# A change to a kernel

A Trainium2 kernel in Tile for eight cores. Each change is traced through the code before it is run; then its result is given, and at the end why.

## The inputs

From the reference program:

~~~python
kernel_name = 'mk_metaformer_d1_conv_nhwc128_9d13c5'
~~~

The reference program's inputs, by name, type and shape, before any split over the cores:

~~~text
x: bfloat16 [4, 256, 128, 128]
L0_conv_wq: bfloat16 [256, 256]
L0_conv_wk: bfloat16 [256, 256]
L0_conv_wv: bfloat16 [256, 256]
L0_conv_wo: bfloat16 [256, 256]
L0_conv_rq: bfloat16 [16, 16, 128, 128]
L0_conv_rk: bfloat16 [16, 16, 128, 128]
L0_conv_rv: bfloat16 [16, 16, 128, 128]
L0_conv_Gq: bfloat16 [16, 1, 1, 1]
L0_conv_Gk: bfloat16 [16, 1, 1, 1]
L0_conv_Gv1: bfloat16 [16, 1, 1, 1]
L0_conv_Gv2: bfloat16 [16, 1, 1, 1]
L0_ffn_gate_w: bfloat16 [64, 128]
L0_ffn_gate_b: bfloat16 [64]
L0_ffn_weight1: bfloat16 [64, 129, 512]
L0_ffn_weight2: bfloat16 [64, 513, 128]
~~~

## The kernel

This version passes the check below. Parts that the changes do not touch are left out, as marked.

~~~python
import concourse.bass as bass
from concourse import mybir
from concourse.masks import make_identity
dt = mybir.dt
AF = mybir.ActivationFunctionType
ALU = mybir.AluOpType
AX = mybir.AxisListType
GROUPS = [list(range(8))]
CORES = ("core_a", "core_b", "hbm")
def input_shard_spec():
    return {
        "x": (None, None, CORES, None),
        "L0_conv_rq": (None, CORES, None, None),
        "L0_conv_rk": (None, CORES, None, None),
        "L0_conv_rv": (None, CORES, None, None),
        "L0_conv_Gq": (CORES, None, None, None),
        "L0_conv_Gk": (CORES, None, None, None),
        "L0_ffn_weight1": (CORES, None, None),
        "L0_ffn_weight2": (CORES, None, None),
    }
def kernel(tc, ins, outs):
    nc = tc.nc
# ... lines 23 to 25 left out
    ACT, DVE, POOL, PE, SP = nc.scalar, nc.vector, nc.gpsimd, nc.tensor, nc.sync
    QK = 2 * 32 * 1024
    VV = 128 * 384
    SLOT = QK + VV
    snd = [nc.dram_tensor(f"snd{n}", [8, SLOT], bf16) for n in range(8)]
    rcv = [nc.dram_tensor(f"rcv{n}", [8, SLOT], bf16) for n in range(8)]
    abd = [nc.dram_tensor(f"abd{k}", [8, 128, 512], bf16) for k in range(8)]
    crd = [nc.dram_tensor(f"crd{n}", [8, 128, 20], f32) for n in range(4)]
    ord_ = [nc.dram_tensor(f"ord{n}", [8, 8, 128], f32) for n in range(4)]
    def coll(stream, out_ap, in_ap, rearrange=None, repeat=None, ns=15000):
        with tc.collective(replica_groups=GROUPS, shared_outs=[out_ap], sems=1, stream=stream) as cc:
            (recv,) = cc.sems
            inc = cc.remote_dma_broadcast_einops(out_ap, in_ap, remote_sem=recv, rearrange=rearrange, repeat=repeat)
            cc.wait_inc(recv, inc, acquire=[out_ap], expected_ns=ns)
    from contextlib import ExitStack
    top = ExitStack()
    cst = top.enter_context(tc.sbuf_pool(name="cst", bufs=1))
    ident = cst.tile([128, 128], bf16, name="ident")
# ... lines 44 to 47 left out
    wk = main.enter_context(tc.sbuf_pool(name="wk", bufs=1))
    ps = main.enter_context(tc.psum_pool(name="ps", bufs=1))
    def WK(tag, bufs, shape, dtype):
        return wk.tile(shape, dtype, tag=tag, bufs=bufs, name=tag)
    def SM(shape, dtype, name):
        return wk.tile(shape, dtype, tag="sm_" + name, bufs=1 if name == "st" else 2, name=name)
    def MISC(shape, dtype, name):
        return ps.tile(shape, dtype, tag="misc", bufs=2, name=name)
    def ACC(name):
        return ps.tile([128, 512], f32, tag="acc", bufs=2, name=name)
    def XT(u):
        n, gb = u // 2, u % 2
        xt = WK("xt", 1, [128, 2, 8, 128], bf16)
        SP.dma_start(xt[:], x[n, :, 8 * gb:8 * gb + 8, :].rearrange("(k p) g j -> p k g j", p=128)
                     if False else x[n, :, :, :].rearrange("(k p) g j -> p k g j", p=128)[:, :, 8 * gb:8 * gb + 8, :])
        return xt
    xts = {0: XT(0)}
    wT = {}
    for nm in ("wq", "wk", "wv", "wo"):
        raw = WK("tt", 1, [128, 2, 256], bf16) if nm in ("wq", "wv") else WK("xr", 1, [128, 2, 256], bf16)
        SP.dma_start(raw[:], ins["L0_conv_" + nm][:, :].rearrange("(m p) c -> p m c", p=128))
        wt = cst.tile([128, 2, 256], bf16, name=nm + "T")
        for kh in range(2):
            pt = MISC([128, 2, 128], bf16, "pt")
            for m in range(2):
                PE.transpose(pt[:, m, :], raw[:, m, kh * 128:(kh + 1) * 128], ident[:])
            DVE.tensor_copy(wt[:, kh, :], pt[:].rearrange("p a b -> p (a b)"))
        wT[nm] = wt
    gv1 = cst.tile([128, 16], f32, name="gv1")
    gv1b = cst.tile([128, 16], bf16, name="gv1b")
    SP.dma_start(gv1b[:], ins["L0_conv_Gv1"][:, :, :, :].rearrange("a b c d -> (a b c d)").partition_broadcast(128))
    DVE.tensor_copy(gv1[:], gv1b[:])
    vs = big.tile([128, 8, 8, 48], bf16, name="vs")
    POOL.memset(vs[:, :, :, 16:32], 0.0)
    def ln_params(st, rows, eps, neg):
        m2 = SM([128, rows], f32, f"m2{rows}")
        df = SM([128, rows], f32, f"df{rows}")
        var = SM([128, rows], f32, f"var{rows}")
        rs = SM([128, rows], f32, f"rs{rows}")
        DVE.tensor_tensor(m2[:], st[:, :, 1], st[:, :, 4], ALU.add)
        DVE.tensor_tensor(df[:], st[:, :, 1], st[:, :, 4], ALU.subtract)
        DVE.tensor_tensor(var[:], st[:, :, 2], st[:, :, 5], ALU.add)
        DVE.tensor_tensor(df[:], df[:], df[:], ALU.mult)
        DVE.tensor_scalar(df[:], df[:], 0.25, eps, op0=ALU.mult, op1=ALU.add)
        DVE.scalar_tensor_tensor(var[:], var[:], 1.0 / 128, df[:], op0=ALU.mult, op1=ALU.add)
        ACT.activation(rs[:], var[:], AF.Ln)
        ACT.activation(rs[:], rs[:], AF.Exp, scale=-0.5)
        if neg:
            DVE.scalar_tensor_tensor(m2[:], m2[:], -0.5, rs[:], op0=ALU.mult, op1=ALU.mult)
        else:
            DVE.tensor_scalar(m2[:], m2[:], 0.5, None, op0=ALU.mult)
        return m2, rs
    def pre(u):
        n, gb = u // 2, u % 2
        xt = xts[u]
        v3 = xt[:].rearrange("p k g j -> p (k g) j")
        st = SM([128, 16, 6], f32, "st16")
        for r in range(16):
            DVE.bn_stats(st[:, r, :], v3[:, r, :])
            if r % 4 == 3:
                yield
        mean, rs = ln_params(st, 16, 1e-6, False)
        yield
        for r in range(16):
            DVE.tensor_scalar(v3[:, r, :], v3[:, r, :], mean[:, r:r + 1], rs[:, r:r + 1], op0=ALU.subtract, op1=ALU.mult)
            if r % 4 == 3:
                yield
        for m in range(2):
            for qk in range(2):
                qs = WK("qs", 2, [128, 4, 8, 32], bf16)
                wt = wT["wq" if qk == 0 else "wk"]
                for ck in range(2):
                    pq = MISC([128, 4, 4, 32], f32, "pq")
                    for kh in range(2):
                        PE.matmul(pq[:].rearrange("p a b c -> p (a b c)"), wt[:, kh, m * 128:(m + 1) * 128],
                                  xt[:, kh, 4 * ck:4 * ck + 4, :].rearrange("p a b -> p (a b)"), start=kh == 0, stop=kh == 1)
                    ACT.activation(qs[:, :, 4 * ck:4 * ck + 4, :], pq[:].rearrange("p g a b -> p a g b"), AF.Copy)
                    if ck == 1:
                        d = snd[u][4 * m:4 * m + 4, qk * 32768:(qk + 1) * 32768].rearrange("d (c f) -> d c f", c=32)
                        ACT.dma_start(d, qs[:].rearrange("p a b c -> p (a b c)"))
                    yield
        for g2 in range(4):
            pv = MISC([128, 2, 256], f32, "pv")
            for gg in range(2):
                for kh in range(2):
                    PE.matmul(pv[:, gg, :], xt[:, kh, 2 * g2 + gg, :], wT["wv"][:, kh, :], start=kh == 0, stop=kh == 1)
            for gg in range(2):
                o = vs[:, :, 2 * g2 + gg, :].rearrange("w d (h c) -> w d h c", c=16)[:, :, 0:3:2, :]
                i0 = pv[:, gg, :].rearrange("w (d h c) -> w d h c", d=8, h=2)
                i1 = gv1[:].rearrange("w (d h) -> w d h", h=2).unsqueeze(3).to_broadcast([128, 8, 2, 16])
                DVE.tensor_tensor(o, i0, i1, ALU.mult)
            yield
        POOL.dma_start(snd[u][:, QK:].rearrange("d (w f) -> w d f", w=128), vs[:].rearrange("w d g c -> w d (g c)"))
        coll("qkv", rcv[u][:, :].flatten(), snd[u][:, :].flatten(), rearrange="R (S c) -> S (R c)")
        yield
    def run(g):
        for _ in g:
            pass
    run(pre(0))
    xts[1] = XT(1)
    gsc_b = cst.tile([128, 2], bf16, name="gsc_b")
    gsc = cst.tile([128, 2], f32, name="gsc")
    for blk in range(8):
        g = ins["L0_conv_Gq"] if blk % 2 == 0 else ins["L0_conv_Gk"]
        ACT.dma_start(gsc_b[16 * blk:16 * blk + 16, :], g[:, :, :, :].rearrange("a b c d -> (a b c d)").partition_broadcast(16))
    DVE.tensor_copy(gsc[:], gsc_b[:])
    Tb = []
    for k in range(2):
        t1 = big.tile([128, 4, 4, 8, 32], bf16, tag=f"T1_{k}", bufs=1, name=f"T1_{k}")
        t2 = big.tile([128, 2, 2, 4, 8, 32], bf16, tag=f"T2_{k}", bufs=1, name=f"T2_{k}")
# ... lines 158 to 160 left out
    Rh = [big.tile([128, 2, 32, 128], bf16, tag=f"R{h}", bufs=1, name=f"R{h}") for h in range(2)]
    for h in range(2):
        for rt in range(2):
# ... lines 164 to 171 left out
    for h in range(2):
        DVE.tensor_scalar(Rh[h][:], Rh[h][:], gsc[:, h:h + 1], None, op0=ALU.mult)
    run(pre(1))
    xts[2] = XT(2)
    gv2b = cst.tile([128, 1], bf16, name="gv2b")
    gv2 = cst.tile([128, 1], f32, name="gv2")
    ACT.dma_start(gv2b[:], ins["L0_conv_Gv2"][:, 0, 0, :].unsqueeze(1).to_broadcast([16, 8, 1]))
    DVE.tensor_copy(gv2[:], gv2b[:])
    rvT = big.tile([128, 128, 48], bf16, name="rvT")
    POOL.memset(rvT[:, :, 16:32], 0.0)
    for h in range(2):
        rvr = WK("tt", 1, [128, 16, 128], bf16)
        ACT.dma_start(
            rvr[:].rearrange("p a b -> p (a b)"),
            ins["L0_conv_rv"][:, h, :, :].rearrange("c (jh jl) w -> c jh (jl w)", jh=8),
        )
# ... lines 188 to 198 left out
    gwT = cst.tile([128, 64], bf16, name="gwT")
    gwr = cst.tile([64, 128], bf16, name="gwr")
# ... lines 201 to 204 left out
    gbb = cst.tile([128, 1], bf16, name="gbb")
    gb_ = cst.tile([128, 1], f32, name="gb_")
# ... lines 207 to 209 left out
    pm16 = cst.tile([128, 1], f32, name="pm16")
    POOL.memset(pm16[0:64, :], 0.0)
    POOL.memset(pm16[64:128, :], 16.0)
    vts, K1s, Es, ABs, lgs = {}, {}, {}, {}, {}
    def load_v(u):
        vt = big.tile([128, 8, 8, 48], bf16, tag="vt", bufs=1, name="vt")
        SP.dma_start(vt[:].rearrange("w s g c -> w s (g c)"), rcv[u][:, QK:].rearrange("s (w f) -> w s f", w=128))
        vts[u] = vt
    def loads(k):
        u, h = k // 2, k % 2
        rq = rcv[u][:, :QK].rearrange("s (k c f) -> s k c f", k=2, c=32)
        T1, T2 = Tb[k % 2]
        K1 = big.tile([128, 8, 128], bf16, tag="K1", bufs=2, name="K1")
        K1r = WK("K1r", 1, [128, 4, 8, 32], bf16)
        SP.dma_start(K1r[:].rearrange("p a b c -> p (a b c)"), rq[:, 1, 16 * h:16 * h + 16, :])
        K1s[k] = (K1, K1r)
        for i in range(8):
            SP.dma_start(
                T1[16 * i:16 * i + 16, i % 4, :, :, :].rearrange("p a b c -> p (a b c)"), rq[i, 0, 16 * h:16 * h + 16, :])
        for rt in range(2):
            for jin in range(2):
                for qk in range(2):
                    p0 = 64 * rt + 32 * jin + 16 * qk
                    for jp in range(2):
                        f0 = (2 * jp + jin) * 256
                        SP.dma_start(
                            T2[p0:p0 + 16, jp, jin, :, :, :].rearrange("p i g j -> p i (g j)"),
                            rq[4 * rt:4 * rt + 4, qk, 16 * h:16 * h + 16, f0:f0 + 256].rearrange("i c f -> c i f"),
                        )
    def k1copy(k):
        K1, K1r = K1s[k]
        DVE.tensor_copy(K1[:].rearrange("p g (a b) -> p a g b", a=4), K1r[:])
    nbs = {}
    def scores(k, jgb):
        h = k % 2
        T1, T2 = Tb[k % 2]
        K1 = K1s[k][0]
        if jgb == 0:
            Es[k] = big.tile([128, 8, 2, 16, 32], bf16, tag="E", bufs=3, name="E")
            nbs[k] = SM([128, 1], f32, "nb")
        E, nb = Es[k], nbs[k]
        sc = ps.tile([128, 2, 512], f32, tag="sc", bufs=2, name="sc")
        for g in range(8):
            for rt in range(2):
                r0 = 64 * rt
                PE.matmul(
                    sc[:, rt, :].rearrange("w (a b i g) -> w a b i g", a=4, b=4, i=4)[:, :, :, :, g],
                    K1[r0:r0 + 64, g, :],
                    T1[r0:r0 + 64, :, :, g, 4 * jgb:4 * jgb + 4].rearrange("p i a b -> p a b i"),
                    start=g == 0, stop=False, skip_group_check=True,
                )
        for jp in range(2):
            for jg in range(4):
                for rt in range(2):
                    r0 = 64 * rt
                    PE.matmul(
                        sc[:, rt, :].rearrange("w (a b i) -> w a b i", a=4, b=4)[:, 2 * jp:2 * jp + 2, jg, :],
                        Rh[h][r0:r0 + 64, jp, 4 * jgb + jg, :],
                        T2[r0:r0 + 64, jp, :, :, :, 4 * jgb + jg].rearrange("p a i g -> p a (i g)"),
                        start=False, stop=jp == 1 and jg == 3, skip_group_check=True,
                    )
        if jgb == 0:
            mx = SM([128, 1], f32, "mx")
            DVE.tensor_reduce(mx[:], sc[:].rearrange("w a b -> w (a b)"), axis=AX.X, op=ALU.max)
            DVE.tensor_scalar(nb[:], mx[:], -1.0 / 16, 12.0, op0=ALU.mult, op1=ALU.add)
        ACT.activation(E[:, jgb, :, :, :].rearrange("w a b c -> w (a b c)"), sc[:].rearrange("w a b -> w (a b)"),
                       AF.Exp, bias=nb[:], scale=1.0 / 16)
    def znorm(k):
        E = Es[k]
        rz = SM([128, 2, 32], f32, "rz")
        rzb = SM([128, 2, 32], bf16, "rzb")
        for rt in range(2):
            pz = ACC("pz")
            for jgb in range(8):
                PE.matmul(pz[:], ident[:], E[:, jgb, rt, :, :].rearrange("w a b -> w (a b)"), start=jgb == 0, stop=jgb == 7)
            DVE.tensor_reduce(rz[:, rt, :], pz[:].rearrange("w (a i) -> w i a", a=16), axis=AX.X, op=ALU.add)
        DVE.reciprocal(rz[:], rz[:])
        DVE.tensor_copy(rzb[:], rz[:])
        for rt in range(2):
            DVE.tensor_tensor(E[:, :, rt, :, :], E[:, :, rt, :, :],
                              rzb[:, rt, :].unsqueeze(1).unsqueeze(1).to_broadcast([128, 8, 16, 32]), ALU.mult)
    def ab_tile(u, q):
        vt = vts[u]
        E2 = (Es[2 * u], Es[2 * u + 1])
        if q == 0:
            ABs[u] = WK("ab", 1, [128, 8, 512], bf16)
        AB = ABs[u]
# ... lines 297 to 314 left out
        else:
            jc = q - 4
            pb = ACC("pb")
            for h in range(2):
                for jl in range(8):
                    jg = 8 * jc + jl
                    for jq in range(4):
# ... lines 322 to 327 left out
                        )
            ABC(AB[:, :, 256:512].rearrange("p i (j g) -> p i j g", g=8)[:, :, 8 * jc:8 * jc + 8, :],
                pb[:].rearrange("p (j i g) -> p i j g", j=8, i=8))
        if q == 7:
            coll("ab", abd[u][:, :, :], AB[:], rearrange="R P S F -> S R P F", ns=12000)
    abc_n = [0]
    def ABC(o, i):
        abc_n[0] += 1
        if abc_n[0] % 2:
            ACT.activation(o, i, AF.Copy)
        else:
            DVE.tensor_copy(o, i)
    txq = []
    outq = []
    def tx_piece(n, gb, m, gh, tb):
        tr = WK("tr", 2, [128, 8, 4, 128], bf16)
        coll("t", tr[:], tb[:, 4 * gh:4 * gh + 4, :], repeat="R p g j -> S p R g j")
        ov = out[n, m * 128:(m + 1) * 128, :, :].rearrange("p (r q) j -> p r q j", r=8)[:, :, 8 * gb + 4 * gh:8 * gb + 4 * gh + 4, :]
        outq.append((ov, tr))
    def tx():
        if txq:
            tx_piece(*txq.pop(0))
        if len(outq) > 1 or (outq and not txq):
            ov, tr = outq.pop(0)
            SP.dma_start(ov, tr[:])
    def post(u):
        n, gb = u // 2, u % 2
        if gb == 0:
            lgs[n] = big.tile([128, 2048], f32, tag="lg", bufs=1, name="lg")
        lg = lgs[n]
        def ldx(m):
            xr = WK("xr", 1, [128, 8, 128], bf16)
            SP.dma_start(xr[:], x[n, m * 128:(m + 1) * 128, 8 * gb:8 * gb + 8, :])
            return xr
        xr = ldx(0)
        ABr = WK("ab", 1, [128, 2, 4, 512], bf16)
        for k in range(2):
            for s4 in range(4):
                SP.dma_start(ABr[32 * s4:32 * s4 + 32, k, :, :],
                             abd[u][4 * k + s4, :, :].rearrange("(t c) f -> c t f", t=4))
        yield
        def wo(m, gh, tt, tb, st):
            pw = MISC([128, 4, 128], f32, "pw")
            PE.matmul(pw[:].rearrange("p a b -> p (a b)"), ident[:], xr[:, 4 * gh:4 * gh + 4, :].rearrange("p a b -> p (a b)"),
                      start=True, stop=False)
            for k in range(2):
                PE.matmul(pw[:], wT["wo"][:, k, m * 128:(m + 1) * 128], ABr[:, k, :, gh * 128:(gh + 1) * 128], start=False, stop=False)
            for k in range(2):
                PE.matmul(
                    pw[:].rearrange("p g (q j) -> p g q j", q=4), wT["wo"][:, k, m * 128:(m + 1) * 128],
                    ABr[:, k, :, 256:512].rearrange("p q (j g) -> p g q j", g=8)[:, 4 * gh:4 * gh + 4, :, :],
                    start=False, stop=k == 1)
            ACT.activation(tt[:, 4 * gh:4 * gh + 4, :], pw[:], AF.Copy)
            ACT.activation(tb[:, 4 * gh:4 * gh + 4, :], pw[:], AF.Copy)
            for r in range(4):
                DVE.bn_stats(st[:, 4 * gh + r, :], pw[:, r, :])
        def apply(m, tt, tb, st):
            nm, rs = ln_params(st, 8, 1e-5, True)
            ln = WK("ln", 2, [128, 8, 128], bf16)
            for r in range(8):
                ACT.activation(ln[:, r, :], tt[:, r, :], AF.Identity, scale=rs[:, r:r + 1], bias=nm[:, r:r + 1])
            for gh in range(2):
                txq.append((n, gb, m, gh, tb))
            return ln
        def gate(m, gq, ln):
            lT = WK("lT", 1, [128, 512], bf16)
            pt = MISC([128, 4, 128], bf16, "pt")
            for a in range(4):
                PE.transpose(pt[:, a, :], ln[:, 4 * gq + a, :], ident[:])
            DVE.tensor_copy(lT[:], pt[:].rearrange("p a b -> p (a b)"))
            return lT
        def gate2(m, gq, lT):
            pl = MISC([128, 512], f32, "pl")
            PE.matmul(pl[64 * m:64 * m + 64, :], gwT[:], lT[:], start=True, stop=True, tile_position=(0, 64 * m))
            c0 = gb * 1024 + gq * 512
            ACT.activation(lg[64 * m:64 * m + 64, c0:c0 + 512], pl[64 * m:64 * m + 64, :], AF.Identity, bias=gb_[64 * m:64 * m + 64, :])
        def bufs_():
            return (WK("tt", 1, [128, 8, 128], f32), WK("tb", 2, [128, 8, 128], bf16), SM([128, 8, 6], f32, "st8"))
        b0 = bufs_()
        wo(0, 0, *b0)
        yield
        wo(0, 1, *b0)
        xr = ldx(1)
        yield
        ln0 = apply(0, *b0)
        yield
        b1 = bufs_()
        wo(1, 0, *b1)
        yield
        wo(1, 1, *b1)
        yield
        ln1 = apply(1, *b1)
        lT = gate(0, 0, ln0)
        yield
        gate2(0, 0, lT)
        lT = gate(0, 1, ln0)
        yield
        gate2(0, 1, lT)
        lT = gate(1, 0, ln1)
        yield
        gate2(1, 0, lT)
        lT = gate(1, 1, ln1)
        yield
        gate2(1, 1, lT)
        yield
    def cand(n):
        lg = lgs[n]
        meta = SM([128, 20], f32, "meta")
        ix = SM([128, 8], dt.uint32, "ix")
        DVE.max(meta[:, 0:8], lg[:])
        DVE.max_index(ix[:], meta[:, 0:8], lg[:])
        ng = SM([128, 1], f32, "ng")
        DVE.tensor_scalar(ng[:], meta[:, 0:1], -1.0, None, op0=ALU.mult)
        se = SM([128, 2], f32, "se")
        for z in range(2):
            junk = WK("qs", 2, [128, 1024], bf16)
            ACT.activation(junk[:], lg[:, 1024 * z:1024 * z + 1024], AF.Exp, bias=ng[:], accum_out=se[:, z:z + 1])
        DVE.tensor_tensor(meta[:, 16:17], se[:, 0:1], se[:, 1:2], ALU.add)
        lo = SM([128, 8], dt.uint32, "lo")
        hi = SM([128, 8], dt.uint32, "hi")
        DVE.tensor_scalar(lo[:], ix[:], 127, None, op0=ALU.bitwise_and)
        DVE.tensor_scalar(hi[:], ix[:], 7, None, op0=ALU.logical_shift_right)
        lof = SM([128, 8], f32, "lof")
        hif = SM([128, 8], f32, "hif")
        DVE.tensor_copy(lof[:], lo[:])
        DVE.tensor_copy(hif[:], hi[:])
        tmp = SM([128, 8], f32, "tmp")
        DVE.tensor_scalar(tmp[:], pm16[:].to_broadcast([128, 8]), 1024.0, None, op0=ALU.mult)
        DVE.tensor_tensor(tmp[:], tmp[:], hif[:], ALU.add)
        DVE.scalar_tensor_tensor(meta[:, 8:16], lof[:], 128.0, tmp[:], op0=ALU.mult, op1=ALU.add)
        DVE.memset(meta[:, 17:20], 0.0)
        coll("cand", crd[n][:, :, :], meta[:], repeat="R p f -> S R p f", ns=8000)
    io = cst.tile([128, 128], f32, name="io")
    POOL.iota(io[:], [[1, 128]], base=0, channel_multiplier=0, allow_small_or_imprecise_dtypes=True)
    toks = cst.tile([128, 4, 4], f32, name="toks")
    prob = cst.tile([128, 4, 4], f32, name="prob")
    lms = {}
    def cand_load(n):
        lm = W[n]["lm"]
        for hf in range(2):
            SP.dma_start(lm[64 * hf:64 * hf + 64, :, :], crd[n][:, :, :].rearrange("r (m e) f -> e (r m) f", m=2))
# ... lines 469 to 496 left out
    W = {}
    def ffn_weights():
        i1, i2 = ins["L0_ffn_weight1"], ins["L0_ffn_weight2"]
        w1 = big.tile([128, 8, 512], bf16, tag="T1_0", bufs=1, name="w1")
        w2 = big.tile([128, 8, 4, 128], bf16, tag="T2_0", bufs=1, name="w2")
        w1b = big.tile([1, 8, 640], bf16, tag="R0", bufs=1, name="w1b")
        SP.dma_start(w1[:], i1[:, 0:128, :].rearrange("e d h -> d e h"))
        for e in range(8):
            SP.dma_start(w2[:, e, :, :], i2[e, 0:512, :].rearrange("(c p) o -> p c o", p=128))
        SP.dma_start(w1b[:, :, 0:512], i1[:, 128:129, :].rearrange("e d h -> d e h"))
        SP.dma_start(w1b[:, :, 512:640], i2[:, 512:513, :].rearrange("e d o -> d e o"))
        W.update(w1=w1, w2=w2, w1b=w1b)
    ones = cst.tile([1, 1], bf16, name="ones")
    DVE.memset(ones[:], 1.0)
    onec = cst.tile([128, 1], bf16, name="onec")
    DVE.memset(onec[:], 1.0)
    pmask = cst.tile([128, 8], bf16, name="pmask")
    pid = nc.vector.partition_id()
    eall = ident[:, 0:64]
    pm2 = cst.tile([128, 64], bf16, name="pm2")
    DVE.tensor_tensor(pm2[:], ident[:, 0:64], ident[:, 64:128], ALU.add)
    DVE.tensor_copy(pmask[:], pm2[:, bass.ds(pid * 8, 8)])
    F = {}
    def fbuf(n):
        return big.tile([128, 4096], bf16, tag="T1_1" if n % 2 == 0 else "T2_1", bufs=1, name=f"fb{n}")
    def consts():
        c = big.tile([128, 8192], bf16, tag="R1", bufs=1, name="fc")
        for n in range(4):
            o = 384 + 1664 * n
            W[n] = dict(
                lm=c[:, o:o + 640].bitcast(f32).rearrange("p (a b) -> p a b", b=20),
                Lc=c[:, o + 640:o + 896].bitcast(f32), Tk=c[:, o + 896:o + 1152].bitcast(f32),
                osb=c[:, o + 1152:o + 1408].bitcast(f32), o8=c[0:8, o + 1408:o + 1664].bitcast(f32))
        idf = c[:, 0:256].bitcast(f32)
        make_identity(nc, idf)
        tri = c[:, 256:384]
        POOL.memset(tri, 1.0)
        POOL.affine_select(tri, tri, pattern=[[1, 128]], compare_op=ALU.is_gt, fill=0.0, base=0, channel_multiplier=-1)
        W.update(idf=idf, tri=tri)
    def rows_of(n):
        return out[:, :, :, :].rearrange("n o i j -> (n o i) j")
# ... lines 538 to 540 left out
        F[n] = dict(fb=fb, Tr=Tr)
# ... lines 542 to 564 left out
        F[n].update(eq=eq, sii=sii)
    def f1b(n):
        fb, Tr = F[n]["fb"], F[n]["Tr"]
        st = SM([128, 4, 6], f32, "st4")
        for c in range(4):
            DVE.bn_stats(st[:, c, :], Tr[:, c, :])
        mean, rs = ln_params(st, 4, 1e-5, False)
# ... lines 572 to 582 left out
        w1, w2, w1b = W["w1"], W["w2"], W["w1b"]
# ... lines 584 to 593 left out
        po = ACC("po")
# ... lines 595 to 606 left out
    def f2(n):
# ... lines 608 to 614 left out
        pr = ACC("pr")
# ... lines 616 to 620 left out
        for d in range(4):
            POOL.indirect_dma_start(
                out=rows_of(n), out_offset=bass.IndirectOffsetOnAxis(ap=sii[:, d:d + 1], axis=0),
                in_=orow[:, d, :], in_offset=None, bounds_check=131071, oob_is_err=False)
    E_ = mybir.EngineType
    with tc.manual_schedule(engines={E_.PE, E_.Activation, E_.DVE, E_.SP, E_.Pool}):
        def step(g, c=1):
            for _ in range(c):
                if g is not None:
                    next(g, None)
        load_v(0)
        loads(0)
        k1copy(0)
        loads(1)
        k1copy(1)
        pr = po = None
        for k in range(16):
            u, h = k // 2, k % 2
            for jgb in range(8):
                scores(k, jgb)
                if jgb == 1 and k > 0:
                    znorm(k - 1)
                if h == 0:
                    if u > 0 and 3 <= jgb <= 6:
                        ab_tile(u - 1, 2 * jgb - 6)
                        ab_tile(u - 1, 2 * jgb - 5)
                    if jgb == 0 and u + 2 < 8:
                        pr = pre(u + 2)
                    if jgb in (0, 2):
                        step(po, 1)
                    if jgb in (1, 3, 4, 5):
                        step(po, 1)
                    if jgb == 6:
                        run(po) if po is not None else None
                        po = None
                    if jgb in (3, 4, 5, 6):
                        step(pr, 2)
                    if jgb == 7:
                        step(pr, 2)
                        if u > 0:
                            load_v(u)
                else:
                    if jgb < 4:
                        step(pr, 2)
                    elif jgb < 6:
                        step(pr, 2)
                    if jgb == 6:
                        run(pr) if pr is not None else None
                        pr = None
                    if jgb == 4 and u >= 3 and u % 2 == 1:
                        cand((u - 3) // 2)
                    if k == 15 and jgb == 0:
                        ffn_weights()
                    if jgb == 5 and u > 0:
                        po = post(u - 1)
                        step(po)
                    if jgb in (6, 7):
                        step(po)
                    if jgb == 7 and u + 3 < 8:
                        xts[u + 3] = XT(u + 3)
                if jgb % 4 == 2:
                    tx()
            if k + 2 < 16:
                loads(k + 2)
                k1copy(k + 2)
        run(po)
        znorm(15)
        while txq or outq:
            tx()
        consts()
        for n in range(3):
            cand_load(n)
        for q in range(8):
            ab_tile(7, q)
        po = post(7)
        step(po)
# ... lines 697 to 700 left out
        run(po)
        while txq or outq:
            tx()
        cand(3)
        f2(0)
# ... lines 706 to 718 left out
~~~

## The check

Each version is built for the chip and then run in the instruction-level simulator with its race detector on. The run must end, and the outputs must be finite and agree with the reference within bounds. A version can fail by a data race, a semaphore race, a deadlock, NaN or inf, wrong values, a read of memory that it has not written, or a refusal by the build. The simulator fills memory that was never written with NaN and refuses most reads of bytes that still belong to an earlier tile. Tile gives a tile its slot at its first write; tiles of one tag take their slots in the order in which the code first writes them, while other ready work may be reordered; a deadlock over slots is found when the kernel is built.

## Change 1, to the kernel above

~~~diff
--- before.py
+++ after.py
@@ -29,13 +29,13 @@
     SLOT = QK + VV
     snd = [nc.dram_tensor(f"snd{n}", [8, SLOT], bf16) for n in range(8)]
     rcv = [nc.dram_tensor(f"rcv{n}", [8, SLOT], bf16) for n in range(8)]
-    abd = [nc.dram_tensor(f"abd{k}", [8, 128, 512], bf16) for k in range(8)]
+    abd = [nc.dram_tensor(f"abd{k}", [4, 8, 32, 512], bf16) for k in range(8)]
     crd = [nc.dram_tensor(f"crd{n}", [8, 128, 20], f32) for n in range(4)]
     ord_ = [nc.dram_tensor(f"ord{n}", [8, 8, 128], f32) for n in range(4)]
-    def coll(stream, out_ap, in_ap, rearrange=None, repeat=None, ns=15000):
+    def coll(stream, out_ap, in_ap, rearrange=None, repeat=None, ns=15000, sizes=None):
         with tc.collective(replica_groups=GROUPS, shared_outs=[out_ap], sems=1, stream=stream) as cc:
             (recv,) = cc.sems
-            inc = cc.remote_dma_broadcast_einops(out_ap, in_ap, remote_sem=recv, rearrange=rearrange, repeat=repeat)
+            inc = cc.remote_dma_broadcast_einops(out_ap, in_ap, remote_sem=recv, rearrange=rearrange, repeat=repeat, sizes=sizes)
             cc.wait_inc(recv, inc, acquire=[out_ap], expected_ns=ns)
     from contextlib import ExitStack
     top = ExitStack()
@@ -55,23 +55,27 @@
         return ps.tile(shape, dtype, tag="misc", bufs=2, name=name)
     def ACC(name):
         return ps.tile([128, 512], f32, tag="acc", bufs=2, name=name)
-    def XT(u):
+    def XT(u, eng=None):
         n, gb = u // 2, u % 2
-        xt = WK("xt", 1, [128, 2, 8, 128], bf16)
-        SP.dma_start(xt[:], x[n, :, 8 * gb:8 * gb + 8, :].rearrange("(k p) g j -> p k g j", p=128)
-                     if False else x[n, :, :, :].rearrange("(k p) g j -> p k g j", p=128)[:, :, 8 * gb:8 * gb + 8, :])
+        xt = WK("xt", 2, [128, 2, 8, 128], bf16)
+        (eng or ACT).dma_start(xt[:], x[n, :, :, :].rearrange("(k p) g j -> p k g j", p=128)[:, :, 8 * gb:8 * gb + 8, :])
         return xt
-    xts = {0: XT(0)}
+    xts = {0: XT(0, SP)}
     wT = {}
     for nm in ("wq", "wk", "wv", "wo"):
-        raw = WK("tt", 1, [128, 2, 256], bf16) if nm in ("wq", "wv") else WK("xr", 1, [128, 2, 256], bf16)
+        raw = WK("qs", 2, [128, 2, 256], bf16)
         SP.dma_start(raw[:], ins["L0_conv_" + nm][:, :].rearrange("(m p) c -> p m c", p=128))
         wt = cst.tile([128, 2, 256], bf16, name=nm + "T")
         for kh in range(2):
             pt = MISC([128, 2, 128], bf16, "pt")
             for m in range(2):
                 PE.transpose(pt[:, m, :], raw[:, m, kh * 128:(kh + 1) * 128], ident[:])
-            DVE.tensor_copy(wt[:, kh, :], pt[:].rearrange("p a b -> p (a b)"))
+            if nm in ("wq", "wk"):
+                for m in range(2):
+                    DVE.tensor_copy(wt[:, kh, m * 128:(m + 1) * 128].rearrange("p (h d c) -> p h d c", h=2, d=4),
+                                    pt[:, m, :].rearrange("p (d h c) -> p h d c", d=4, h=2))
+            else:
+                DVE.tensor_copy(wt[:, kh, :], pt[:].rearrange("p a b -> p (a b)"))
         wT[nm] = wt
     gv1 = cst.tile([128, 16], f32, name="gv1")
     gv1b = cst.tile([128, 16], bf16, name="gv1b")
@@ -97,54 +101,66 @@
         else:
             DVE.tensor_scalar(m2[:], m2[:], 0.5, None, op0=ALU.mult)
         return m2, rs
-    def pre(u):
-        n, gb = u // 2, u % 2
+    PS = {}
+    def pre_stats(u, part):
+        v3 = xts[u][:].rearrange("p k g j -> p (k g) j")
+        if part == 0:
+            PS[u] = dict(st=SM([128, 16, 6], f32, "st16"))
+        st = PS[u]["st"]
+        for r in range(8 * part, 8 * part + 8):
+            DVE.bn_stats(st[:, r, :], v3[:, r, :])
+        if part == 1:
+            PS[u]["mr"] = ln_params(st, 16, 1e-6, False)
+    def pre_apply(u, part):
+        v3 = xts[u][:].rearrange("p k g j -> p (k g) j")
+        mean, rs = PS[u]["mr"]
+        for r in range(8 * part, 8 * part + 8):
+            DVE.tensor_scalar(v3[:, r, :], v3[:, r, :], mean[:, r:r + 1], rs[:, r:r + 1], op0=ALU.subtract, op1=ALU.mult)
+    def pre_conv(u, idx):
+        m, qk, ck = idx // 4, idx // 2 % 2, idx % 2
         xt = xts[u]
-        v3 = xt[:].rearrange("p k g j -> p (k g) j")
-        st = SM([128, 16, 6], f32, "st16")
-        for r in range(16):
-            DVE.bn_stats(st[:, r, :], v3[:, r, :])
-            if r % 4 == 3:
-                yield
-        mean, rs = ln_params(st, 16, 1e-6, False)
-        yield
-        for r in range(16):
-            DVE.tensor_scalar(v3[:, r, :], v3[:, r, :], mean[:, r:r + 1], rs[:, r:r + 1], op0=ALU.subtract, op1=ALU.mult)
-            if r % 4 == 3:
-                yield
-        for m in range(2):
-            for qk in range(2):
-                qs = WK("qs", 2, [128, 4, 8, 32], bf16)
-                wt = wT["wq" if qk == 0 else "wk"]
-                for ck in range(2):
-                    pq = MISC([128, 4, 4, 32], f32, "pq")
-                    for kh in range(2):
-                        PE.matmul(pq[:].rearrange("p a b c -> p (a b c)"), wt[:, kh, m * 128:(m + 1) * 128],
-                                  xt[:, kh, 4 * ck:4 * ck + 4, :].rearrange("p a b -> p (a b)"), start=kh == 0, stop=kh == 1)
-                    ACT.activation(qs[:, :, 4 * ck:4 * ck + 4, :], pq[:].rearrange("p g a b -> p a g b"), AF.Copy)
-                    if ck == 1:
-                        d = snd[u][4 * m:4 * m + 4, qk * 32768:(qk + 1) * 32768].rearrange("d (c f) -> d c f", c=32)
-                        ACT.dma_start(d, qs[:].rearrange("p a b c -> p (a b c)"))
-                    yield
-        for g2 in range(4):
-            pv = MISC([128, 2, 256], f32, "pv")
-            for gg in range(2):
-                for kh in range(2):
-                    PE.matmul(pv[:, gg, :], xt[:, kh, 2 * g2 + gg, :], wT["wv"][:, kh, :], start=kh == 0, stop=kh == 1)
-            for gg in range(2):
-                o = vs[:, :, 2 * g2 + gg, :].rearrange("w d (h c) -> w d h c", c=16)[:, :, 0:3:2, :]
-                i0 = pv[:, gg, :].rearrange("w (d h c) -> w d h c", d=8, h=2)
-                i1 = gv1[:].rearrange("w (d h) -> w d h", h=2).unsqueeze(3).to_broadcast([128, 8, 2, 16])
-                DVE.tensor_tensor(o, i0, i1, ALU.mult)
-            yield
+        if ck == 0:
+            PS[u]["qs"] = WK("qs", 2, [128, 4, 8, 32], bf16)
+        qs = PS[u]["qs"]
+        wt = wT["wq" if qk == 0 else "wk"]
+        pq = MISC([128, 4, 4, 32], f32, "pq")
+        for kh in range(2):
+            PE.matmul(pq[:].rearrange("p a b c -> p (a b c)"), wt[:, kh, m * 128:(m + 1) * 128],
+                      xt[:, kh, 4 * ck:4 * ck + 4, :].rearrange("p a b -> p (a b)"), start=kh == 0, stop=kh == 1)
+        ACT.activation(qs[:, :, 4 * ck:4 * ck + 4, :], pq[:].rearrange("p g a b -> p a g b"), AF.Copy)
+        if ck == 1:
+            for h in range(2):
+                o = h * 32768 + qk * 16384
+                d = snd[u][4 * m:4 * m + 4, o:o + 16384].rearrange("d (c f) -> d c f", c=16)
+                POOL.dma_start(d, qs[64 * h:64 * h + 64, :, :, :].rearrange("p a b c -> p (a b c)"))
+    def pre_v(u, g2):
+        xt = xts[u]
+        pv = MISC([128, 2, 256], f32, "pv")
+        for gg in range(2):
+            for kh in range(2):
+                PE.matmul(pv[:, gg, :], xt[:, kh, 2 * g2 + gg, :], wT["wv"][:, kh, :], start=kh == 0, stop=kh == 1)
+        for gg in range(2):
+            o = vs[:, :, 2 * g2 + gg, :].rearrange("w d (h c) -> w d h c", c=16)[:, :, 0:3:2, :]
+            i0 = pv[:, gg, :].rearrange("w (d h c) -> w d h c", d=8, h=2)
+            i1 = gv1[:].rearrange("w (d h) -> w d h", h=2).unsqueeze(3).to_broadcast([128, 8, 2, 16])
+            DVE.tensor_tensor(o, i0, i1, ALU.mult)
+    def pre_send(u):
         POOL.dma_start(snd[u][:, QK:].rearrange("d (w f) -> w d f", w=128), vs[:].rearrange("w d g c -> w d (g c)"))
         coll("qkv", rcv[u][:, :].flatten(), snd[u][:, :].flatten(), rearrange="R (S c) -> S (R c)")
-        yield
-    def run(g):
-        for _ in g:
-            pass
-    run(pre(0))
-    xts[1] = XT(1)
+    def pre_ln(u):
+        for part in range(2):
+            pre_stats(u, part)
+        for part in range(2):
+            pre_apply(u, part)
+    def pre_all(u):
+        pre_ln(u)
+        for i in range(8):
+            pre_conv(u, i)
+        for i in range(4):
+            pre_v(u, i)
+        pre_send(u)
+    pre_all(0)
+    xts[1] = XT(1, SP)
     gsc_b = cst.tile([128, 2], bf16, name="gsc_b")
     gsc = cst.tile([128, 2], f32, name="gsc")
     for blk in range(8):
@@ -171,16 +187,17 @@
                     )
     for h in range(2):
         DVE.tensor_scalar(Rh[h][:], Rh[h][:], gsc[:, h:h + 1], None, op0=ALU.mult)
-    run(pre(1))
-    xts[2] = XT(2)
+    pre_all(1)
+    xts[2] = XT(2, SP)
+    pre_ln(2)
     gv2b = cst.tile([128, 1], bf16, name="gv2b")
     gv2 = cst.tile([128, 1], f32, name="gv2")
     ACT.dma_start(gv2b[:], ins["L0_conv_Gv2"][:, 0, 0, :].unsqueeze(1).to_broadcast([16, 8, 1]))
     DVE.tensor_copy(gv2[:], gv2b[:])
     rvT = big.tile([128, 128, 48], bf16, name="rvT")
     POOL.memset(rvT[:, :, 16:32], 0.0)
-    for h in range(2):
-        rvr = WK("tt", 1, [128, 16, 128], bf16)
+    def rv_setup(h):
+        rvr = WK("xt", 2, [128, 16, 128], bf16)
         ACT.dma_start(
             rvr[:].rearrange("p a b -> p (a b)"),
             ins["L0_conv_rv"][:, h, :, :].rearrange("c (jh jl) w -> c jh (jl w)", jh=8),
@@ -217,25 +234,26 @@
         vts[u] = vt
     def loads(k):
         u, h = k // 2, k % 2
-        rq = rcv[u][:, :QK].rearrange("s (k c f) -> s k c f", k=2, c=32)
+        rq = rcv[u][:, h * 32768:(h + 1) * 32768]
         T1, T2 = Tb[k % 2]
         K1 = big.tile([128, 8, 128], bf16, tag="K1", bufs=2, name="K1")
         K1r = WK("K1r", 1, [128, 4, 8, 32], bf16)
-        SP.dma_start(K1r[:].rearrange("p a b c -> p (a b c)"), rq[:, 1, 16 * h:16 * h + 16, :])
+        SP.dma_start(K1r[:].rearrange("p a b c -> p (a b c)"), rq[:, 16384:].rearrange("s (c f) -> s c f", c=16))
         K1s[k] = (K1, K1r)
         for i in range(8):
             SP.dma_start(
-                T1[16 * i:16 * i + 16, i % 4, :, :, :].rearrange("p a b c -> p (a b c)"), rq[i, 0, 16 * h:16 * h + 16, :])
+                T1[16 * i:16 * i + 16, i % 4, :, :, :].rearrange("p a b c -> p (a b c)"),
+                rq[i, 0:16384].rearrange("(c f) -> c f", c=16))
+        rt2 = rq.rearrange("i (q f) -> q i f", q=32)
         for rt in range(2):
             for jin in range(2):
-                for qk in range(2):
-                    p0 = 64 * rt + 32 * jin + 16 * qk
-                    for jp in range(2):
-                        f0 = (2 * jp + jin) * 256
-                        SP.dma_start(
-                            T2[p0:p0 + 16, jp, jin, :, :, :].rearrange("p i g j -> p i (g j)"),
-                            rq[4 * rt:4 * rt + 4, qk, 16 * h:16 * h + 16, f0:f0 + 256].rearrange("i c f -> c i f"),
-                        )
+                p0 = 64 * rt + 32 * jin
+                for jp in range(2):
+                    f0 = (2 * jp + jin) * 256
+                    SP.dma_start(
+                        T2[p0:p0 + 32, jp, jin, :, :, :].rearrange("p i g j -> p i (g j)"),
+                        rt2[:, 4 * rt:4 * rt + 4, f0:f0 + 256],
+                    )
     def k1copy(k):
         K1, K1r = K1s[k]
         DVE.tensor_copy(K1[:].rearrange("p g (a b) -> p a g b", a=4), K1r[:])
@@ -274,7 +292,8 @@
             DVE.tensor_scalar(nb[:], mx[:], -1.0 / 16, 12.0, op0=ALU.mult, op1=ALU.add)
         ACT.activation(E[:, jgb, :, :, :].rearrange("w a b c -> w (a b c)"), sc[:].rearrange("w a b -> w (a b)"),
                        AF.Exp, bias=nb[:], scale=1.0 / 16)
-    def znorm(k):
+    rzs = {}
+    def zsum(k):
         E = Es[k]
         rz = SM([128, 2, 32], f32, "rz")
         rzb = SM([128, 2, 32], bf16, "rzb")
@@ -285,9 +304,11 @@
             DVE.tensor_reduce(rz[:, rt, :], pz[:].rearrange("w (a i) -> w i a", a=16), axis=AX.X, op=ALU.add)
         DVE.reciprocal(rz[:], rz[:])
         DVE.tensor_copy(rzb[:], rz[:])
-        for rt in range(2):
-            DVE.tensor_tensor(E[:, :, rt, :, :], E[:, :, rt, :, :],
-                              rzb[:, rt, :].unsqueeze(1).unsqueeze(1).to_broadcast([128, 8, 16, 32]), ALU.mult)
+        rzs[k] = rzb
+    def norm(k, rt):
+        E = Es[k]
+        DVE.tensor_tensor(E[:, :, rt, :, :], E[:, :, rt, :, :],
+                          rzs[k][:, rt, :].unsqueeze(1).unsqueeze(1).to_broadcast([128, 8, 16, 32]), ALU.mult)
     def ab_tile(u, q):
         vt = vts[u]
         E2 = (Es[2 * u], Es[2 * u + 1])
@@ -329,7 +350,7 @@
             ABC(AB[:, :, 256:512].rearrange("p i (j g) -> p i j g", g=8)[:, :, 8 * jc:8 * jc + 8, :],
                 pb[:].rearrange("p (j i g) -> p i j g", j=8, i=8))
         if q == 7:
-            coll("ab", abd[u][:, :, :], AB[:], rearrange="R P S F -> S R P F", ns=12000)
+            coll("ab", abd[u][:, :, :, :], AB[:], rearrange="R (t c) S F -> S t R c F", ns=12000, sizes={"t": 4})
     abc_n = [0]
     def ABC(o, i):
         abc_n[0] += 1
@@ -350,86 +371,67 @@
         if len(outq) > 1 or (outq and not txq):
             ov, tr = outq.pop(0)
             SP.dma_start(ov, tr[:])
-    def post(u):
+    P = {}
+    def ldx(u, m):
+        n, gb = u // 2, u % 2
+        xr = WK("xr", 1, [128, 8, 128], bf16)
+        ACT.dma_start(xr[:], x[n, m * 128:(m + 1) * 128, 8 * gb:8 * gb + 8, :])
+        P[u]["xr"] = xr
+    def post_load(u):
         n, gb = u // 2, u % 2
         if gb == 0:
             lgs[n] = big.tile([128, 2048], f32, tag="lg", bufs=1, name="lg")
-        lg = lgs[n]
-        def ldx(m):
-            xr = WK("xr", 1, [128, 8, 128], bf16)
-            SP.dma_start(xr[:], x[n, m * 128:(m + 1) * 128, 8 * gb:8 * gb + 8, :])
-            return xr
-        xr = ldx(0)
+        P[u] = {}
+        ldx(u, 0)
         ABr = WK("ab", 1, [128, 2, 4, 512], bf16)
         for k in range(2):
-            for s4 in range(4):
-                SP.dma_start(ABr[32 * s4:32 * s4 + 32, k, :, :],
-                             abd[u][4 * k + s4, :, :].rearrange("(t c) f -> c t f", t=4))
-        yield
-        def wo(m, gh, tt, tb, st):
-            pw = MISC([128, 4, 128], f32, "pw")
-            PE.matmul(pw[:].rearrange("p a b -> p (a b)"), ident[:], xr[:, 4 * gh:4 * gh + 4, :].rearrange("p a b -> p (a b)"),
-                      start=True, stop=False)
-            for k in range(2):
-                PE.matmul(pw[:], wT["wo"][:, k, m * 128:(m + 1) * 128], ABr[:, k, :, gh * 128:(gh + 1) * 128], start=False, stop=False)
-            for k in range(2):
-                PE.matmul(
-                    pw[:].rearrange("p g (q j) -> p g q j", q=4), wT["wo"][:, k, m * 128:(m + 1) * 128],
-                    ABr[:, k, :, 256:512].rearrange("p q (j g) -> p g q j", g=8)[:, 4 * gh:4 * gh + 4, :, :],
-                    start=False, stop=k == 1)
-            ACT.activation(tt[:, 4 * gh:4 * gh + 4, :], pw[:], AF.Copy)
-            ACT.activation(tb[:, 4 * gh:4 * gh + 4, :], pw[:], AF.Copy)
-            for r in range(4):
-                DVE.bn_stats(st[:, 4 * gh + r, :], pw[:, r, :])
-        def apply(m, tt, tb, st):
-            nm, rs = ln_params(st, 8, 1e-5, True)
-            ln = WK("ln", 2, [128, 8, 128], bf16)
-            for r in range(8):
-                ACT.activation(ln[:, r, :], tt[:, r, :], AF.Identity, scale=rs[:, r:r + 1], bias=nm[:, r:r + 1])
-            for gh in range(2):
-                txq.append((n, gb, m, gh, tb))
-            return ln
-        def gate(m, gq, ln):
-            lT = WK("lT", 1, [128, 512], bf16)
-            pt = MISC([128, 4, 128], bf16, "pt")
-            for a in range(4):
-                PE.transpose(pt[:, a, :], ln[:, 4 * gq + a, :], ident[:])
-            DVE.tensor_copy(lT[:], pt[:].rearrange("p a b -> p (a b)"))
-            return lT
-        def gate2(m, gq, lT):
-            pl = MISC([128, 512], f32, "pl")
-            PE.matmul(pl[64 * m:64 * m + 64, :], gwT[:], lT[:], start=True, stop=True, tile_position=(0, 64 * m))
-            c0 = gb * 1024 + gq * 512
-            ACT.activation(lg[64 * m:64 * m + 64, c0:c0 + 512], pl[64 * m:64 * m + 64, :], AF.Identity, bias=gb_[64 * m:64 * m + 64, :])
-        def bufs_():
-            return (WK("tt", 1, [128, 8, 128], f32), WK("tb", 2, [128, 8, 128], bf16), SM([128, 8, 6], f32, "st8"))
-        b0 = bufs_()
-        wo(0, 0, *b0)
-        yield
-        wo(0, 1, *b0)
-        xr = ldx(1)
-        yield
-        ln0 = apply(0, *b0)
-        yield
-        b1 = bufs_()
-        wo(1, 0, *b1)
-        yield
-        wo(1, 1, *b1)
-        yield
-        ln1 = apply(1, *b1)
-        lT = gate(0, 0, ln0)
-        yield
-        gate2(0, 0, lT)
-        lT = gate(0, 1, ln0)
-        yield
-        gate2(0, 1, lT)
-        lT = gate(1, 0, ln1)
-        yield
-        gate2(1, 0, lT)
-        lT = gate(1, 1, ln1)
-        yield
-        gate2(1, 1, lT)
-        yield
+            ACT.dma_start(ABr[:, k, :, :], abd[u][:, 4 * k:4 * k + 4, :, :].rearrange("t s c f -> (s c) t f"))
+        P[u]["ab"] = ABr
+    def wo(u, m, gh):
+        p = P[u]
+        if gh == 0:
+            p[m] = WK("tb", 2, [128, 8, 128], bf16)
+        xr, ABr, tb = p["xr"], p["ab"], p[m]
+        pw = MISC([128, 4, 128], f32, "pw")
+        PE.matmul(pw[:].rearrange("p a b -> p (a b)"), ident[:], xr[:, 4 * gh:4 * gh + 4, :].rearrange("p a b -> p (a b)"),
+                  start=True, stop=False)
+        for k in range(2):
+            PE.matmul(pw[:], wT["wo"][:, k, m * 128:(m + 1) * 128], ABr[:, k, :, gh * 128:(gh + 1) * 128], start=False, stop=False)
+        for k in range(2):
+            PE.matmul(
+                pw[:].rearrange("p g (q j) -> p g q j", q=4), wT["wo"][:, k, m * 128:(m + 1) * 128],
+                ABr[:, k, :, 256:512].rearrange("p q (j g) -> p g q j", g=8)[:, 4 * gh:4 * gh + 4, :, :],
+                start=False, stop=k == 1)
+        ACT.activation(tb[:, 4 * gh:4 * gh + 4, :], pw[:], AF.Copy)
+        if gh == 1 and m == 0:
+            ldx(u, 1)
+        txq.append((u // 2, u % 2, m, gh, tb))
+    def pstats(u, m):
+        st = SM([128, 8, 6], f32, "st8")
+        for r in range(8):
+            DVE.bn_stats(st[:, r, :], P[u][m][:, r, :])
+        P[u][("mr", m)] = ln_params(st, 8, 1e-5, True)
+    def papply(u, m):
+        nm, rs = P[u][("mr", m)]
+        ln = WK("ln", 2, [128, 8, 128], bf16)
+        for r in range(8):
+            ACT.activation(ln[:, r, :], P[u][m][:, r, :], AF.Identity, scale=rs[:, r:r + 1], bias=nm[:, r:r + 1])
+        P[u][("ln", m)] = ln
+    def gate(u, m, gq):
+        ln = P[u][("ln", m)]
+        lT = WK("lT", 1, [128, 512], bf16)
+        pt = MISC([128, 4, 128], bf16, "pt")
+        for a in range(4):
+            PE.transpose(pt[:, a, :], ln[:, 4 * gq + a, :], ident[:])
+        DVE.tensor_copy(lT[:], pt[:].rearrange("p a b -> p (a b)"))
+        P[u][("lT", m, gq)] = lT
+    def gate2(u, m, gq):
+        lg = lgs[u // 2]
+        lT = P[u][("lT", m, gq)]
+        pl = MISC([128, 512], f32, "pl")
+        PE.matmul(pl[64 * m:64 * m + 64, :], gwT[:], lT[:], start=True, stop=True, tile_position=(0, 64 * m))
+        c0 = (u % 2) * 1024 + gq * 512
+        ACT.activation(lg[64 * m:64 * m + 64, c0:c0 + 512], pl[64 * m:64 * m + 64, :], AF.Identity, bias=gb_[64 * m:64 * m + 64, :])
     def cand(n):
         lg = lgs[n]
         meta = SM([128, 20], f32, "meta")
@@ -624,67 +626,118 @@
                 in_=orow[:, d, :], in_offset=None, bounds_check=131071, oob_is_err=False)
     E_ = mybir.EngineType
     with tc.manual_schedule(engines={E_.PE, E_.Activation, E_.DVE, E_.SP, E_.Pool}):
-        def step(g, c=1):
-            for _ in range(c):
-                if g is not None:
-                    next(g, None)
         load_v(0)
         loads(0)
         k1copy(0)
         loads(1)
         k1copy(1)
-        pr = po = None
-        for k in range(16):
-            u, h = k // 2, k % 2
-            for jgb in range(8):
-                scores(k, jgb)
-                if jgb == 1 and k > 0:
-                    znorm(k - 1)
-                if h == 0:
-                    if u > 0 and 3 <= jgb <= 6:
-                        ab_tile(u - 1, 2 * jgb - 6)
-                        ab_tile(u - 1, 2 * jgb - 5)
-                    if jgb == 0 and u + 2 < 8:
-                        pr = pre(u + 2)
-                    if jgb in (0, 2):
-                        step(po, 1)
-                    if jgb in (1, 3, 4, 5):
-                        step(po, 1)
-                    if jgb == 6:
-                        run(po) if po is not None else None
-                        po = None
-                    if jgb in (3, 4, 5, 6):
-                        step(pr, 2)
-                    if jgb == 7:
-                        step(pr, 2)
-                        if u > 0:
-                            load_v(u)
-                else:
-                    if jgb < 4:
-                        step(pr, 2)
-                    elif jgb < 6:
-                        step(pr, 2)
-                    if jgb == 6:
-                        run(pr) if pr is not None else None
-                        pr = None
-                    if jgb == 4 and u >= 3 and u % 2 == 1:
+        def slot(u, s):
+            k = 2 * u + s // 8
+            w2, w3 = u + 2, u + 3
+            if s in (0, 8) and k > 0:
+                zsum(k - 1)
+            if u == 0:
+                if s in (4, 8):
+                    rv_setup(s // 8)
+            if s == 0 and u > 1:
+                wo(u - 2, 0, 1)
+            if s in (1, 2):
+                if k > 0:
+                    norm(k - 1, s - 1)
+                if u > 1:
+                    wo(u - 2, 1, s - 1)
+            if s in (1, 2, 3) and w2 < 8:
+                for i in ((0, 1), (2, 3, 4), (5, 6, 7))[s - 1]:
+                    pre_conv(w2, i)
+            if 4 <= s <= 7 and u > 0:
+                ab_tile(u - 1, 2 * s - 8)
+                ab_tile(u - 1, 2 * s - 7)
+            if u > 1:
+                if s == 3:
+                    pstats(u - 2, 0)
+                if s == 4:
+                    pstats(u - 2, 1)
+                if s == 5:
+                    papply(u - 2, 0)
+                if s == 7:
+                    papply(u - 2, 1)
+                if s == 9:
+                    gate(u - 2, 0, 0)
+                if s == 10:
+                    gate2(u - 2, 0, 0)
+                    gate(u - 2, 0, 1)
+                if s == 11:
+                    gate2(u - 2, 0, 1)
+                    gate(u - 2, 1, 0)
+                if s == 12:
+                    gate2(u - 2, 1, 0)
+                    gate(u - 2, 1, 1)
+                if s == 13:
+                    gate2(u - 2, 1, 1)
+                    if u % 2 == 1:
                         cand((u - 3) // 2)
-                    if k == 15 and jgb == 0:
-                        ffn_weights()
-                    if jgb == 5 and u > 0:
-                        po = post(u - 1)
-                        step(po)
-                    if jgb in (6, 7):
-                        step(po)
-                    if jgb == 7 and u + 3 < 8:
-                        xts[u + 3] = XT(u + 3)
-                if jgb % 4 == 2:
-                    tx()
-            if k + 2 < 16:
-                loads(k + 2)
-                k1copy(k + 2)
-        run(po)
-        znorm(15)
+            if w2 < 8 and s in (9, 10):
+                pre_v(w2, 2 * s - 18)
+                pre_v(w2, 2 * s - 17)
+                if s == 10:
+                    pre_send(w2)
+            if w3 < 8:
+                if s == 8:
+                    xts[w3] = XT(w3)
+                if s in (11, 12):
+                    pre_stats(w3, s - 11)
+                if s in (13, 14):
+                    pre_apply(w3, s - 13)
+            if s in (11, 12):
+                norm(k - 1, s - 11)
+            if s in (2, 5, 8, 11):
+                tx()
+            if s == 13 and u > 0:
+                post_load(u - 1)
+            if s == 15 and u > 0:
+                wo(u - 1, 0, 0)
+            if s == 7 and u > 0:
+                load_v(u)
+        for u in range(8):
+            for s in range(16):
+                k = 2 * u + s // 8
+                if u == 7 and s == 8:
+                    ffn_weights()
+                scores(k, s % 8)
+                slot(u, s)
+                if s % 8 == 7 and k + 2 < 16:
+                    loads(k + 2)
+                    k1copy(k + 2)
+        def finish_post(u, first):
+            for m, gh in ((0, 0), (0, 1), (1, 0), (1, 1)):
+                if (m, gh) != (0, 0) or first:
+                    wo(u, m, gh)
+                if gh == 1:
+                    pstats(u, m)
+                    papply(u, m)
+            for m in range(2):
+                for gq in range(2):
+                    gate(u, m, gq)
+                    gate2(u, m, gq)
+        zsum(15)
+        norm(15, 0)
+        norm(15, 1)
+        wo(6, 0, 1)
+        wo(6, 1, 0)
+        wo(6, 1, 1)
+        for q in range(8):
+            ab_tile(7, q)
+            if q == 1:
+                pstats(6, 0)
+                papply(6, 0)
+            if q == 3:
+                pstats(6, 1)
+                papply(6, 1)
+        post_load(7)
+        for m in range(2):
+            for gq in range(2):
+                gate(6, m, gq)
+                gate2(6, m, gq)
         while txq or outq:
             tx()
         consts()
@@ -692,13 +745,11 @@
             cand_load(n)
         for q in range(8):
             ab_tile(7, q)
-        po = post(7)
-        step(po)
         for n in range(2):
             merge(n)
             f1a(n)
             f1b(n)
-        run(po)
+        finish_post(7, True)
         while txq or outq:
             tx()
         cand(3)
~~~

### Trace

1. Hunks in order.
- `abd` becomes [4, 8, 32, 512]; `coll` takes `sizes`.
- `XT`: tag "xt" goes to 2 bufs, and the DMA issues on ACT or SP. Raw weights use tag "qs". wq/wk columns are permuted to (h d c).
- `pre` is split into `pre_stats`, `pre_apply`, `pre_conv`, `pre_v` and `pre_send`. The snd layout becomes h-major and its q/k DMA moves to POOL.
- `rv_setup` takes "xt" slots in place of "tt".
- `loads` reads the new layout; T2 DMAs cover 32 partitions.
- `znorm` becomes `zsum` and `norm`.
- The "ab" collective has a new rearrange.
- `post` is split into `post_load`, `wo`, `pstats`, `papply`, `gate` and `gate2`; tag "tt" goes away.
- The main loop is driven by `slot(u, s)`, and the tail is rewritten. The last hunk drops `po = post(7)` and `step(po)`, replaces `run(po)` with `finish_post(7, True)`, and leaves its context lines.

2. Space. "xt" grows by one slot of 2*8*128*2 = 4096 bytes. "tt" held [128, 8, 128] f32, which is 4096 bytes, and is gone. Net growth there is zero. PSUM stays sc 2x2, misc 2, acc 2, which is 8 banks.

3. Does the q/k layout agree? `pt` columns (d h c) go to (h d c), so pq partition 64h + 16d + c holds rank d. The DMA takes 64 partitions by 1024 elements into [4, 16, 1024] at `o = h * 32768 + qk * 16384`. The reader takes `rcv[u][:, h * 32768:...]`, with keys at 16384 and queries at 0. `rt2` has q = 16*qk + c, matching T2's 32 partitions. The bytes agree.

4. Does the "ab" layout agree? AB is [128, 8, 512], and P splits into t=4, c=32. The destination is t, R, c, F = [4, 8, 32, 512]. `post_load` reads `"t s c f -> (s c) t f"`: c steps 512 and s steps 32*512, so they merge into 128 rows. Partition 32*s4 + c holds rank 4k + s4, as before. This closes at the read line.

5. "xt" at the start. XT(0) and XT(1) are consumed by `pre_all`. XT(2) is normalised by `pre_ln(2)` and stays live until `pre_v(2, ·)` at s=9, 10 of u=0. `rv_setup(0)` at s=4 takes the other slot. Does `rv_setup(1)` at s=8 need XT(2)'s slot? The first `rvr` can be released after its own readers (lines left out), so a slot from the free pool serves. XT(3), also at s=8, follows the second `rvr`. A strict ring would tie the second `rvr` to XT(2), but the slots come from a free pool. This place is tight; no failure is established.

6. E, 3 bufs. E[2u] starts at s=0 and E[2u+1] at s=8. `ab_tile(u - 1, ·)` reads E[2u-2] and E[2u-1] at s=4..7, before s=8. `zsum(2u-1)` at s=0 and `norm` at s=1, 2 precede these reads; `norm(2u)` runs at s=11, 12. This fits. `load_v(u)` at s=7 follows the last ab_tile.

7. "tb", 2 bufs. For u=3, entries of post 1 are pushed at s=15 of u=2 and at s=0, 1, 2. `tx()` pops at s=2, 5, 8, 11. The next first write is `wo(2, 0, 0)` at s=15, after the four pops and after `papply` at s=5, 7. "tr" keeps its pattern: one out DMA is issued when two are pending. "ln" is written at s=5, 7 and last read at s=13. "lg": `cand` is called at s=13 before `post_load(u - 1)` gets the next one. These close.

8. "xr", 1 buf. `ldx(u, 1)` comes after both reads of the first xr in `wo(u, 0, 1)`, and its last reader is `wo(u, 1, 1)` at s=2, ahead of the next `ldx` at s=13.

9. "ab", 1 buf, steady state. AB(u-1) is written at s=4..7 and sent at q == 7. ABr(u-1) is loaded at s=13 and read by `wo` at s=15 and at s=0, 1, 2 of the next u. The next AB comes at s=4. The alternation holds through u=7, where `wo(6, 0, 1)`, `wo(6, 1, 0)` and `wo(6, 1, 1)` stand before the tail's ab_tile.

10. The tail in code order. New lines: `for q in range(8): ab_tile(7, q)` with pstats and papply of 6, then `post_load(7)`, gates; behind them, as before the change, stand `while txq or outq`, `consts()`, `cand_load`. After that the last hunk still carries, as context, `for q in range(8):` / `ab_tile(7, q)`. So unit 7's ab_tile runs a second time. Nothing removes it; only `po = post(7)` and `step(po)` below it go.

11. What does the second run allocate? At q == 0, `ABs[u] = WK("ab", 1, [128, 8, 512], bf16)` creates a third tail tile of the one-slot tag: AB(7), ABr(7), AB'(7). ABr(7) is written by the ACT DMAs of `post_load(7)`. Its readers are the `wo(7, ·, ·)` matmuls in `finish_post(7, True)`, which stands after the second loop. AB'(7) therefore needs a slot that is freed only by those later matmuls.

12. Can the later `wo(7)` run ahead? The region is `tc.manual_schedule` over PE, ACT, DVE, SP and Pool, so queue order follows the code. Lines of ab_tile for q < 4 are left out, but the printed branch for q = 4..7 writes AB' through `ABC(AB[:, :, 256:512]...)` on ACT and DVE in turn. Those writes wait for ABr's release. PE allocates `pb = ACC("pb")` per q from two banks, each freed by its ABC. At the latest, q=4 and q=5 fill both banks, and q=6's matmuls wait on q=4's ABC. The `wo(7)` matmuls stand behind q=6 and q=7 on PE. The cycle is ABC, ABr release, wo(7), pb matmuls, ABC.

13. Could wrong values or a stale read come first? Slot release depends on all accessors of ABr, so Tile waits rather than overwriting. The second collective into `abd[7]` would lie behind the blocked writes. The slot cycle is found when the kernel is built, before simulation.

14. Remaining: f1a, f1b and merge are partly left out and do not bear on this. `sizes={"t": 4}` is a builder keyword that the Trainium skill does not describe; no refusal can be shown from it.

15. Ranking. The duplicated `ab_tile(7, q)` over the one-slot "ab" tag, with ABr(7) still to be read, blocks on every schedule that keeps code order. The "xt" question in step 5, if it failed, would be a slot wait too. The forecast is a deadlock over slots, found at build.

Verdict before the run: it deadlocks (chance of passing: 3 in 100).

### Result

The version deadlocked.

~~~text
concourse.bass_interp.DeadlockException: Deadlock detected!
Tile ab_11011 (needed by I-11045, InstActivation from kernel.py::358) is waiting for a slot of tag 'ab' (without tag= or offset=, a tile's tag is its name) of pool 'wk' (bufs=1); all of that tag's slots are held by ab_10930.
Tile pa_11080 (needed by I-11081, InstMatmult from kernel.py::328) is waiting for a slot of tag 'acc' of pool 'ps' (bufs=2); all of that tag's slots are held by pa_11012, pa_11046.
If the tiles on a line above must be live at the same time, raise bufs= for their tag or give some of them another tag.
Core 0, ins I-11082, InstMatmult from kernel.py::328 deadlocked waiting for instruction I-11081, InstMatmult from kernel.py::328 to start in instruction I-11082
Core 0, ins I-11083, InstMatmult from kernel.py::328 deadlocked waiting for instruction I-11082, InstMatmult from kernel.py::328 to start in instruction I-11083
Core 0, ins I-11085, InstMatmult from kernel.py::328 deadlocked waiting for instruction I-11084, Inst
~~~

## Trying a fix

Steps 10 to 12 found it: ab_11011 is the second run's AB, needed by I-11045; ab_10930, the holder, is post_load(7)'s tile; pa_11012 and pa_11046 fill "acc" before pa_11080. The message is cut. Removing the leftover loop keeps the new one, which feeds post_load(7).

~~~diff
--- before.py
+++ after.py
@@ -744,6 +744,4 @@
         for n in range(3):
             cand_load(n)
-        for q in range(8):
-            ab_tile(7, q)
         for n in range(2):
             merge(n)
~~~

With one ab_tile(7, q) loop left, the tail writes only AB(7) and then ABr(7) under the one-slot tag, and finish_post(7, True) reads the latter with no later tile waiting. No slot count or space grows. The run may now reach faults that the deadlock hid: the gate's statistics read bf16 tb where they read f32 before, and left-out lines may rest on old names. Neither is established, so a pass is the likelier outcome. Chance of passing: 80 in 100.

The patched version passed the check.

The run confirms that the second loop was the fault and that nothing behind it fails this check; the patched version was not run on a chip. The patch cures the fault and gives up nothing of the change, since the first tail loop still computes and sends unit 7's tiles. The forecast's two doubts, bf16 `tb` and left-out lines resting on old names, did not come true here; no run tested those hunks alone.

## Why change 1 failed

With bufs=1, two tiles of one tag cannot be live together; that comes from the message, and `tc.manual_schedule` keeps code order on each queue. ab_10930 is freed only after the `wo(7)` matmuls of `finish_post(7, True)`. On PE these stand behind the matmuls of pa_11080, which wait for an "acc" slot, and the copies that would free those slots write ab_11011, which waits for ab_10930. In the kernel before the change, the loop at that place was unit 7's only one, and `post(7)`, which loads `ABr`, came after it.

On a chip. The build stops while the instructions are being ordered, so no program exists and nothing reaches a chip.

The trace in hindsight. The forecast of a deadlock was right, and steps 10 to 12 decided it.

Step 12 ends the cycle with "wo(7), pb matmuls, ABC"; the message shows the stall on pa tiles, at the third allocation of the second run. The step's bound "At the latest" stands, and it avoided the left-out pa branch.

Step 7 says "ln" is "last read at s=13"; `gate(u - 2, 1, 1)` reads it last at s=12, and s=13 has `gate2`, which reads lT.

The patched version keeps the `xt` order of step 5 and the `sizes={"t": 4}` of step 14, so those doubts close for this check.

To carry over. When a loop is moved in a hand-ordered tail, check that its old copy is gone; a second run of code that allocates from a bufs=1 tag can wait on a tile whose readers stand, on their own queue, behind instructions of that second run.
